# A change to a kernel

A Trainium2 kernel in raw Bass. Each change is traced through the code before it is run; then its result is given, and at the end why.

## The inputs

From the reference program:

~~~python
kernel_name = 'mk_adj_resnorm_d4_adj_128_c7d676'
~~~

The reference program's inputs, by name, type and shape:

~~~text
x: float32 [2708, 128]
adj: float32 [2708, 2708]
L0_gnn_W: float32 [128, 128]
L0_gnn_a: float32 [256, 1]
L1_gnn_W: float32 [128, 128]
L1_gnn_b: float32 [128]
L2_gnn_W: float32 [128, 128]
L2_gnn_a: float32 [64]
L3_gnn_msg_w: float32 [128, 256]
L3_gnn_msg_b: float32 [128]
L3_gnn_upd_w: float32 [128, 256]
L3_gnn_upd_b: float32 [128]
L3_gnn_ln_w: float32 [128]
L3_gnn_ln_b: float32 [128]
~~~

## The kernel

This version passes the check below. Parts that the changes do not touch are left out, as marked.

~~~python
from contextlib import ExitStack
import concourse.bass as bass
from concourse import mybir
F32 = mybir.dt.float32
BF16 = mybir.dt.bfloat16
I32 = mybir.dt.int32
U32 = mybir.dt.uint32
ALU = mybir.AluOpType
ACT = mybir.ActivationFunctionType
AX = mybir.AxisListType
P = 128
D = 128
HEADS, HD = 4, 32
SLOPE = 0.2
EPS = 1e-5
NEG_INF = 9.0e15
BANK = 512
NB = 22
SEGS = 8
SEG = 340
W2 = D + HEADS
RING = 8
ROWS = 2
EARLY = 4
FIRST = 5
AHEAD = 15
LATE = 14
TAIL = 7
TAIL1 = 6
TOP = 7
CAP = 4
EDGE = 2 * 64 + 65
LISTED = EDGE + 128
EW = LISTED + 128
GROUPS2 = [(0, 4), (4, 4), (8, 4), (12, 4), (16, 3), (19, 2), (21, 1)]
QUEUE3 = 6
MSLOTS = 10
SUMS = 7 - CAP
LEAD3 = 3
PAIRS = 11
PAIR, SECOND = 246, 120
OWN = (SECOND, PAIR - SECOND)
KM, KO = 14, 24
O1, O2, O3 = 2 * D + 1, D + HEADS, 3 * D
W3 = D
def wait_apart(eng, always, waits):
    waits = [(s, v if isinstance(v, int) else eng.to_reg(v)) for s, v in waits if not (isinstance(v, int) and v == 0)]
    eng.wait_ge(always, 1)
    for s, v in waits:
        eng.wait_ge(s, v)
class Steps:
    def __init__(self, eng, sem, per_call=0, always=None):
        self.eng, self.sem, self.per_call, self.always = eng, sem, per_call, always
        self.base, self.count = 0, 0
    def call(self, n):
        assert self.count in (0, self.per_call), self.count
        self.base, self.count = n * self.per_call, 0
    def done(self, instruction, apart=False):
        instruction.then_inc(self.sem, 1)
        self.count += 1
        if apart:
            wait_apart(self.eng, self.always, [(self.sem, self.base + self.count)])
        else:
            self.eng.wait_ge(self.sem, self.base + self.count)
def build(nc, x, xT, adj, adjT, w0, w0T, a0, w1T, b1, w2, w2T, a2, wsT, wdT, msg_b, u1T, u2T, upd_b, ln_w, ln_b, out):
    N = x.shape[0]
    LAST = N - P * (NB - 1)
    assert N == PAIR * (PAIRS - 1) + SECOND + P and 0 < LAST < P and SEGS * SEG >= N > (SEGS - 1) * SEG
    def dram(name, shape):
        return nc.dram_tensor(name, shape, F32).ap()
    near0 = dram("near0", (N, D))
    own1 = dram("own1", (N, O1))
    near2, near2f = dram("near2", (N, W2)), dram("near2f", (N, D))
    own2 = dram("own2", (N, O2))
    near3 = dram("near3", (N, W3))
    own3 = dram("own3", (N, O3))
    epem = [dram(f"e{c}", (N, 1)) for c in range(2)]
    sj = [dram(f"sj{c}", (N, 1)) for c in range(HEADS)]
    ctx = ExitStack()
    with ctx:
        def sb(name, shape, dt=F32, life=ctx):
            return life.enter_context(nc.sbuf_tensor(name, shape, dt))
        def sem(name):
            return ctx.enter_context(nc.semaphore(name))
        def flat(buffer, at, n, w):
            return buffer[:, :, :].rearrange("p a b -> p (a b)")[:, at:at + n * w].rearrange("p (n w) -> p n w", w=w)
        def rn(n):
            return P if n < NB - 1 else LAST
        chunks = [(c, min(BANK, N - c)) for c in range(0, N, BANK)]
        CH = len(chunks)
        def blocks_of(c):
            return list(range(4 * c, min(4 * c + 4, NB)))
        def mm(pe, dst, lhsT, rhs, start, stop):
            return pe.matmul(dst, lhsT, rhs, start=start, stop=stop, skip_group_check=True)
        ident, ones = sb("ident", [P, P]), sb("ones", [P, P])
        others, before = sb("others", [P, P]), sb("before", [P, P])
        owned = sb("owned", [P, NB])
        iota = sb("iota", [P, CAP * P])
        places = sb("places", [P, SEGS * 8])
        offs = sb("offs", [P, SEGS * 8])
        ecol = sb("ecol", [P, CAP])
        selz = sb("selz", [P, 4])
        eps = sb("eps", [P, 1])
        w0T_s, w0a, w1T_s = sb("w0T_s", [P, D]), sb("w0a", [P, D + 1]), sb("w1T_s", [P, D])
        w2c = sb("w2c", [P, D + 2 * HEADS])
        a0_s, a2_s = sb("a0_s", [P, 1]), sb("a2_s", [P, 2 * HEADS])
        w3c, u2T_s = sb("w3c", [P, 3 * D]), sb("u2T_s", [P, D])
        b1_b, b3_b = sb("b1_b", [P, D]), sb("b3_b", [P, 2 * D])
        lnw_b, lnb_b = sb("lnw_b", [P, D]), sb("lnb_b", [P, D])
        wa_sum, thr = sb("wa_sum", [P, 1]), sb("thr", [P, 1])
        flag = sb("flag", [P, 1], I32)
        X = sb("X", [P, NB, D])
        hwu = sb("hwu", [P, NB, W2])
        edges = sb("edges", [P, NB, 2 * SEGS * 8])
        lrow = sb("lrow", [P, NB])
        T8, diag = sb("T8", [P, NB, 8]), sb("diag", [P, NB])
        IX = sb("IX", [P, NB, TOP], I32)
        posf = sb("posf", [P, NB, TOP])
        uf = sb("uf", [P, 2, NB])
        u3 = sb("u3", [P, NB, 4], BF16)
        w3 = sb("w3", [P, NB, 32], BF16)
        zd = sb("zd", [P, NB, 2])
        ee = sb("ee", [P, 2, NB])
        emx, gm = sb("emx", [P, 2]), sb("gm", [2, 3])
        gsum = sb("gsum", [P, 2])
        nmx0 = sb("nmx0", [P, 1])
        wts = sb("wts", [P, 3, NB])
        dinv = sb("dinv", [P, 2, NB])
        rz0 = sb("rz0", [P, 2, NB])
        st6 = sb("st6", [P, 4, 6])
        mv = sb("mv", [P, NB, 2])
        std = sb("std", [P, NB])
        rstd = sb("rstd", [P, NB])
        nmr = sb("nmr", [P, NB])
        cnt = sb("cnt", [P, NB])
        negs = sb("negs", [P, NB])
        rowid = sb("rowid", [P, NB])
        wf = sb("wf", [P, 3, NB])
        WIX = sb("WIX", [P, NB], I32)
        rank = sb("rank", [P, 6, NB])
        bad, badv = sb("bad", [P, 8]), sb("badv", [P, 4, NB])
        bads = sb("bads", [P, 1])
        life = ExitStack()
        ring = sb("ring", [P, RING, N], life=life)
        binT = sb("binT", [P, 2, N], BF16, life=life)
        rows = sb("rows", [P, ROWS, N], life=life)
        xT_s = sb("xT_s", [P, NB * D], life=life)
        accT = sb("accT", [P, 2, BANK], life=life)
        tt = sb("tt", [P, 2, 4, D], life=life)
        xcT = sb("xcT", [P, 2, BANK], life=life)
        V64 = sb("V64", [P, 2, SEGS * 8], life=life)
        I64 = sb("I64", [P, 2, SEGS * 8], U32, life=life)
        pos8 = sb("pos8", [P, 2, 8], U32, life=life)
        j64 = sb("j64", [P, SEGS * 8], life=life)
        look = sb("look", [P, TOP, SEGS * 8], life=life)
        found = sb("found", [P, TOP], life=life)
        life.close()
        hw1 = xT_s[:, :].rearrange("p (n d) -> p n d", d=D)
        w2T_s = accT[:, 0, 0:D]
        zsb = xcT
        life = ExitStack()
        pd3 = sb("pd3", [P, NB, D], life=life)
        x3T = sb("x3T", [P, NB, P], life=life)
        layer2_life = ExitStack()
        G2 = sb("G2", [P, NB, D], life=layer2_life)
        sum2 = sb("sum2", [P, 2, 4, D], life=layer2_life)
        layer2_life.close()
        G3 = sb("G3", [P, QUEUE3, TOP + 1, D], life=life)
        Go = sb("Go", [P, 2, CAP, D], life=life)
        agg = sb("agg", [P, 2, D], life=life)
        msgo, aggS = sb("msgo", [P, 2, CAP, D], life=life), sb("aggS", [P, 2, 2 * P], life=life)
        hh, xb = sb("hh", [P, 2, D], life=life), sb("xb", [P, 2, D], life=life)
        t3, yo = sb("t3", [P, 2, D], life=life), sb("yo", [P, 2, 2, D], life=life)
        A = sb("A", [P, CAP, 2 * P], life=life)
        E2 = sb("E2", [P, NB, EW], life=life)
        more = sb("more", [P, 2, NB, SEGS * 8], life=life)
        M = sb("M", [P, MSLOTS, CAP * P], life=life)
        Mh = sb("Mh", [P, 2, CAP * P], life=life)
        listed = sb("listed", [P, CAP, EDGE], life=life)
        ownL = sb("ownL", [P, 2, CAP, D], life=life)
        entry, erow = sb("entry", [P, 11, CAP, 2], life=life), sb("erow", [P, 11, CAP], life=life)
        IO = sb("IO", [P, 11, CAP], I32, life=life)
        life.close()
        life = ExitStack()
        g_xT = sb("g_xT", [P, N], life=life)
        u1_b = sb("u1_b", [P, N], life=life)
        junk = sb("junk", [P, N], life=life)
        grows = sb("grows", [P, 4, N], life=life)
        cols = sb("cols", [P, 2, N], life=life)
        G = sb("G", [P, KO, W2], life=life)
        prodg = sb("prodg", [P, KO, D], life=life)
        zero = sb("zero", [1, P + BANK], life=life)
        a0g = sb("a0g", [P, 2], life=life)
        wag, wa1 = sb("wag", [P, 2, P], life=life), sb("wa1", [P, 2], life=life)
        xo = sb("xo", [P, D], life=life)
        Z, rz, gnmx = sb("Z", [P, HEADS], life=life), sb("rz", [P, HEADS], life=life), sb("gnmx", [P, HEADS], life=life)
        zz, ez, ge = sb("zz", [P, 4], life=life), sb("ez", [P, 2], life=life), sb("ge", [P, 2], life=life)
        dpos, dsum = sb("dpos", [P, 1], life=life), sb("dsum", [P, 1], life=life)
        t, t2 = sb("t", [P, D], life=life), sb("t2", [P, D], life=life)
        gst6, gmv, gstd, grstd = (sb("gst6", [P, 6], life=life), sb("gmv", [P, 2], life=life), sb("gstd", [P, 2], life=life),
                                  sb("grstd", [P, 1], life=life))
        xTb, hwm, o1 = sb("xTb", [P, P], life=life), sb("hwm", [P, D], life=life), sb("o1", [P, O1], life=life)
        in2, in3 = sb("in2", [P, O2], life=life), sb("in3", [P, O3], life=life)
        n3t, o3, yt = sb("n3t", [P, W3], life=life), sb("o3", [P, O3], life=life), sb("yt", [P, D], life=life)
        st6g, mvg = sb("st6g", [P, PAIRS, 6], life=life), sb("mvg", [P, NB, 2], life=life)
        stdg, rstdg = sb("stdg", [P, NB], life=life), sb("rstdg", [P, NB], life=life)
        tg, x2T = sb("tg", [P, PAIRS, D], life=life), sb("x2T", [P, PAIRS, D], life=life)
        life.close()
        GP = PAIRS
        own1_all = flat(grows, 0, NB, O1)
        n2t = flat(grows, NB * O1, NB, W2)
        o2t = flat(cols, 0, NB, O2)
        ps = ctx.enter_context(nc.psum_tensor("ps", [P, 8 * BANK], F32))
        def bank(b, at=0, width=BANK):
            return ps[:, b * BANK + at:b * BANK + at + width]
        acc = ps[:, 6 * BANK:6 * BANK + D]
        trn = ps[:, 6 * BANK + D:6 * BANK + 2 * D]
        prj = ps[:, 7 * BANK:8 * BANK]
        list_bank = ps[:, (8 - CAP) * BANK:8 * BANK].rearrange("p (k e) -> p k e", e=BANK)
        threes = [(q, min(3, GP - q)) for q in range(0, GP, 3)]
        def yps(g):
            return ps[:, 3 * g * BANK:3 * g * BANK + GP * D].rearrange("p (q d) -> p q d", d=D)
        def p2ps(c, m):
            at, w = (6 + c % 2) * BANK, D + 2 * HEADS
            return ps[:, at:at + m * w].rearrange("p (q w) -> p q w", w=w)
        s_const = sem("s_const")
        s_near = sem("s_near")
        s_w, s_x, s_w2, s_diag, s_xl = sem("s_w"), sem("s_x"), sem("s_w2"), sem("s_diag"), sem("s_xl")
        s_ring = [sem(f"s_ring{b}") for b in range(RING)]
        s_rows = [sem(f"s_rows{b}") for b in range(ROWS)]
        s_later = [sem(f"s_later{b}") for b in range(ROWS)]
        s_n2, s_n3, s_out = sem("s_n2"), sem("s_n3"), [sem("s_out_a"), sem("s_out_b")]
        s_g = [sem(f"s_g{b}") for b in range(8)]
        s_go = [sem("s_go_a"), sem("s_go_b")]
        k_set = sem("k_set")
        (p_wa, p_hw, p_e, p_ecol, p_gm, p_w2a) = (sem("p_wa"), sem("p_hw"), sem("p_e"), sem("p_ecol"),
                                                              sem("p_gm"), sem("p_w2a"))
        p_l0, p_z, p_sum, p_hw1, p_l1 = sem("p_l0"), sem("p_z"), sem("p_sum"), sem("p_hw1"), sem("p_l1")
        p_tail, p_t, p_xT, p_pr = sem("p_tail"), sem("p_t"), sem("p_xT"), sem("p_pr")
        p_rank, p_list, p_d = sem("p_rank"), sem("p_list"), sem("p_d")
        p_agg, p_opre, p_sums, p_nf = sem("p_agg"), sem("p_opre"), sem("p_sums"), sem("p_nf")
        c_hw, c_sg, c_w, c_hws, c_zs = sem("c_hw"), sem("c_sg"), sem("c_w"), sem("c_hws"), sem("c_zs")
        c_acc, c_std, c_x, c_xT, c_hw1, c_pr = sem("c_acc"), sem("c_std"), sem("c_x"), sem("c_xT"), sem("c_hw1"), sem("c_pr")
        c_neg, c_dinv, c_d = sem("c_neg"), sem("c_dinv"), sem("c_d")
        c_msg, c_msgo, c_aggS, c_h = sem("c_msg"), sem("c_msgo"), sem("c_aggS"), sem("c_h")
        v_few, v_set, v_wa, v_u3, v_w2a, v_e, v_w3 = (sem("v_few"), sem("v_set"), sem("v_wa"), sem("v_u3"), sem("v_w2a"),
                                                      sem("v_e"), sem("v_w3"))
        v_max, v_row, v_pos, v_rs, v_mv, v_nm = sem("v_max"), sem("v_row"), sem("v_pos"), sem("v_rs"), sem("v_mv"), sem("v_nm")
        v_rank, v_M, v_list, v_A, v_win, v_x3 = sem("v_rank"), sem("v_M"), sem("v_list"), sem("v_A"), sem("v_win"), sem("v_x3")
        v_h, v_out, v_s, v_pre, v_agg, v_opre = sem("v_h"), sem("v_out"), sem("v_s"), sem("v_pre"), sem("v_agg"), sem("v_opre")
        o_look, o_ix, o_g = sem("o_look"), sem("o_ix"), sem("o_g")
        s_bad, s_flag = sem("s_bad"), sem("s_flag")
        s_o1a, s_p2c, s_st2, s_st2o, s_yc, s_mvg, s_sg = (sem("s_o1a"), sem("s_p2c"), sem("s_st2"), sem("s_st2o"), sem("s_yc"),
                                                          sem("s_mvg"), sem("s_sg"))
        s_x2T, s_x2, s_x2c, s_p2, s_yT, s_c1 = sem("s_x2T"), sem("s_x2"), sem("s_x2c"), sem("s_p2"), sem("s_yT"), sem("s_c1")
        g_w, g_wa, g_was, g_wac, g_u, g_uc = sem("g_w"), sem("g_wa"), sem("g_was"), sem("g_wac"), sem("g_u"), sem("g_uc")
        g_in = {l: sem(f"g_in_{l}") for l in (1, 0, 2, 3)}
        g_dve = {l: sem(f"g_dve_{l}") for l in (1, 0, 2, 3)}
        g_act = {l: sem(f"g_act_{l}") for l in (0, 2, 3)}
        g_pe = {l: sem(f"g_pe_{l}") for l in (0, 2, 3)}
        g_st = {l: sem(f"g_st_{l}") for l in (1, 0, 2, 3)}
        g_rows = {l: sem(f"g_rows_{l}") for l in (0, 2, 3)}
        g_prod = {l: sem(f"g_prod_{l}") for l in (0, 2, 3)}
        g_acc = {l: sem(f"g_acc_{l}") for l in (0, 2, 3)}
        g_sj, g_sum, g_gelu, g_last = sem("g_sj"), sem("g_sum"), sem("g_gelu"), sem("g_last")
        block = ctx.enter_context(nc.Block())
        def apart(eng, *waits):
            wait_apart(eng, s_const, waits)
        def rows_of(it, h):
            return it * PAIR + h * SECOND
        def layer1_io(sp, r):
            for h in range(2):
                sp.dma_start(own1_all[:, h::2, :],
                             bass.AP(own1.tensor, rows_of(0, h) * O1, [[O1, P], [PAIR * O1, PAIRS], [1, O1]])).then_inc(s_o1a, 16)
            for g in range(2):
                sp.wait_ge(s_p2c, 8 * r + 4 * g + 4)
                for t_, table, w, stored in ((n2t, near2, W2, s_st2), (o2t, own2, O2, s_st2o)):
                    for h in range(2):
                        n = g * GP + (g * GP + h) % 2
                        count = len(range(n, (g + 1) * GP, 2))
                        sp.dma_start(bass.AP(table.tensor, rows_of(n // 2, h) * w, [[w, OWN[h]], [PAIR * w, count], [1, w]]),
                                     t_[0:OWN[h], n:(g + 1) * GP:2, :]).then_inc(stored, 16)
                    if g:
                        sp.dma_start(table[N - P + OWN[1]:N, :], t_[OWN[1]:P, NB - 1, :]).then_inc(stored, 16)
            sp.wait_ge(s_st2, 16 * 5 * (r + 1))
            sp.wait_ge(s_st2o, 16 * 5 * (r + 1))
        def layer1_act(act, r):
            for at, m in chunks:
                act.activation(g_xT[:, at:at + m], ps[:, at:at + m], ACT.Copy).then_inc(s_yc, 1)
            for g in range(2):
                act.wait_ge(s_mvg, 2 * r + g + 1)
                act.activation(stdg[:, g * GP:(g + 1) * GP], mvg[:, g * GP:(g + 1) * GP, 1], ACT.Sqrt,
                               bias=eps[:, 0:1]).then_inc(s_sg, 1)
                act.wait_ge(s_x2T, 2 * r + g + 1)
                if g:
                    act.wait_ge(s_p2, 8 * r + 4 * g)
                act.activation(x2T[:, :, :], yps(g), ACT.Copy).then_inc(s_x2c, 1)
                for c, (q, m) in enumerate(threes):
                    act.wait_ge(s_p2, 8 * r + 4 * g + c + 1)
                    src = p2ps(c, m)
                    n = g * GP + q
                    act.activation(n2t[:, n:n + m, :], src[:, :, 0:W2], ACT.Copy)
                    act.activation(o2t[:, n:n + m, D:O2], src[:, :, W2:W2 + HEADS], ACT.Copy).then_inc(s_p2c, 1)
        def layer1_pe(pe, r):
            pe.wait_ge(s_yc, len(chunks) * (r + 1))
            for g in range(2):
                for q in range(GP):
                    n = g * GP + q
                    start = rows_of(n // 2, n % 2)
                    last = pe.transpose(yps(g)[:, q, :], g_xT[:, start:start + P], ident[:, :])
                last.then_inc(s_yT, 1)
            for g in range(2):
                pe.wait_ge(s_x2, 2 * r + g + 1)
                for q in range(GP):
                    last = pe.transpose(yps(g)[:, q, :], o2t[:, g * GP + q, 0:D], ident[:, :])
                last.then_inc(s_x2T, 1)
                pe.wait_ge(s_x2c, 2 * r + g + 1)
                for c, (q, m) in enumerate(threes):
                    if 8 * r + 4 * g + c >= 2:
                        pe.wait_ge(s_p2c, 8 * r + 4 * g + c - 1)
                    for k in range(m):
                        last = mm(pe, p2ps(c, m)[:, k, :], x2T[:, q + k, :], w2c[:, :], True, True)
                    last.then_inc(s_p2, 1)
        def layer1_dve(dve, r):
            c1 = Steps(dve, s_c1)
            c1.base = r * 10
            for g in range(2):
                at = slice(g * GP, (g + 1) * GP)
                dve.wait_ge(s_yT, 2 * r + g + 1)
                dve.wait_ge(s_o1a, 32 * (r + 1))
                if g:
                    dve.wait_ge(s_x2, 2 * r + g)
                c1.done(dve.tensor_tensor(tg[:, :, :], yps(g), own1_all[:, at, D:2 * D], ALU.add))
                c1.done(dve.tensor_tensor(tg[:, :, :], tg[:, :, :], own1_all[:, at, 2 * D:O1].broadcast_to([P, GP, D]), ALU.mult))
                c1.done(dve.scalar_tensor_tensor(out=tg[:, :, :], in0=tg[:, :, :], scalar=0.0, in1=own1_all[:, at, 0:D],
                                                 op0=ALU.max, op1=ALU.add))
                for q in range(GP):
                    last = dve.bn_stats(st6g[:, q, :], tg[:, q, :])
                c1.done(last)
                for q in range(GP):
                    last = dve.bn_aggr(mvg[:, g * GP + q, :], st6g[:, q, :])
                last.then_inc(s_mvg, 1)
                dve.wait_ge(s_sg, 2 * r + g + 1)
                c1.done(dve.reciprocal(rstdg[:, at], stdg[:, at]))
                for q in range(GP):
                    n = g * GP + q
                    last = dve.tensor_scalar(o2t[:, n, 0:D], tg[:, q, :], mvg[:, n, 0:1], rstdg[:, n:n + 1], ALU.subtract,
                                             ALU.mult)
                last.then_inc(s_x2, 1)
            assert c1.count == 10
        TURNS = -(-N // KO)
        GTAIL = N - KO * (TURNS - 1)
        def general_if_needed(eng, path):
            eng.wait_ge(s_flag, 1)
            with eng.If(eng.value_load(flag[0:1, 0:1], min_val=0, max_val=1) > 0):
                path(eng)
        def every_block(eng, body):
            with eng.Fori(0, PAIRS) as it:
                for h in range(2):
                    body(it * 2 + h, it, h)
        def every_turn(eng, n, body):
            with eng.Fori(0, TURNS - 1) as c:
                body(n * TURNS + c, c * KO, KO)
            body(n * TURNS + (TURNS - 1), (TURNS - 1) * KO, GTAIL)
        DVE0 = dict(scores=10, weights=12, stats=15, normal=19, hw=22)
        DVE2 = dict(mask=2, stats=19, normal=21, table=23)
        DVE3 = dict(nf=1, stats=4, stats2=11, out=13)
        ACT0, ACT2, ACT3 = dict(p=1, std=2, xTb=3), dict(p=HEADS, std=HEADS + 1, xTb=HEADS + 2), dict(aT=1, h=2, std=3, std2=4)
        PE0, PE2, PE3 = dict(trn=1, prj=2, y=3), dict(trn=1, prj=2), dict(prj=1)
        def step(n, steps, name):
            return n * max(steps.values()) + steps[name]
        def head_step(n, hd, k):
            return n * DVE2["table"] + (DVE2["mask"] + 3 * hd + k)
        def general_sp(sp):
            for c in range(2):
                sp.dma_start(a0g[:, c:c + 1], a0[c * D:(c + 1) * D, :]).then_inc(g_w, 16)
            sp.dma_start(g_xT[:, :], xT).then_inc(g_w, 16)
            def own_rows(n, it, h, table, src):
                return table[bass.ds(rows_of(it, h), OWN[h]), :], src[0:OWN[h], :]
            def last_two(table, src):
                sp.dma_start(table[N - P + OWN[1]:N, :], src[OWN[1]:P, :]).then_inc(g_last, 16)
            def first(n, it, h):
                sp.dma_start(grows[:, 0, 0:N], adj[bass.ds(rows_of(it, h), P), :]).then_inc(g_in[1], 16)
                apart(sp, (g_dve[1], n * 3 + 3))
                sp.dma_start(*own_rows(n, it, h, epem[0], ge[:, 0:1])).then_inc(g_st[1], 16)
                sp.dma_start(*own_rows(n, it, h, epem[1], ge[:, 1:2])).then_inc(g_st[1], 16)
# ... lines 387 to 393 left out
            def turns(n, l, table, w):
                def one(m, at, K):
                    sp.dma_start(G[:, 0:K, 0:w], table[bass.ds(at, K), :].partition_broadcast(P)).then_inc(g_rows[l], 16)
                    apart(sp, (g_prod[l], m + 1))
                every_turn(sp, n, one)
            def layer0(n, it, h):
                start = rows_of(it, h)
                sp.dma_start(grows[:, 0, 0:N], adj[bass.ds(start, P), :]).then_inc(g_in[0], 16)
                sp.dma_start(cols[:, 0, :], adjT[bass.ds(start, P), :]).then_inc(g_in[0], 16)
                sp.dma_start(xo[:, :], x[bass.ds(start, P), :]).then_inc(g_in[0], 16)
                turns(n, 0, near0, D)
                apart(sp, (g_dve[0], step(n, DVE0, "hw")))
                sp.dma_start(*own_rows(n, it, h, own1, o1[:, :])).then_inc(g_st[0], 16)
                apart(sp, (g_pe[0], step(n, PE0, "y")))
# ... lines 408 to 418 left out
            def layer2(n, it, h):
                start = rows_of(it, h)
                sp.dma_start(cols[:, 0, :], adj[bass.ds(start, P), :]).then_inc(g_in[2], 16)
                sp.dma_start(in2[:, :], own2[bass.ds(start, P), :]).then_inc(g_in[2], 16)
                for c in range(HEADS):
                    sp.dma_start(u1_b[:, :], sj[c].rearrange("n a -> (n a)").partition_broadcast(P)).then_inc(g_sj, 16)
                    apart(sp, (g_dve[2], head_step(n, c, 1)))
                turns(n, 2, near2, W2)
                apart(sp, (g_dve[2], step(n, DVE2, "table")))
                sp.dma_start(*own_rows(n, it, h, near3, n3t[:, :])).then_inc(g_st[2], 16)
                sp.dma_start(*own_rows(n, it, h, own3, o3[:, :])).then_inc(g_st[2], 16)
# ... lines 430 to 434 left out
            def layer3(n, it, h):
                start = rows_of(it, h)
                sp.dma_start(grows[:, 0, 0:N], adj[bass.ds(start, P), :]).then_inc(g_in[3], 16)
                sp.dma_start(in3[:, :], own3[bass.ds(start, P), :]).then_inc(g_in[3], 16)
                turns(n, 3, near3, W3)
                apart(sp, (g_dve[3], step(n, DVE3, "out")))
                sp.dma_start(*own_rows(n, it, h, out, yt[:, :])).then_inc(g_st[3], 16)
# ... lines 442 to 450 left out
            def layer0(n, it, h):
                act.wait_ge(g_dve[0], step(n, DVE0, "scores"))
                act.activation(grows[:, 1, 0:N], grows[:, 1, 0:N], ACT.Exp, bias=gnmx[:, 0:1], accum_out=Z[:, 0:1]).then_inc(g_act[0], 1)
                act.wait_ge(g_dve[0], step(n, DVE0, "stats"))
                act.activation(gstd[:, 1:2], dsum[:, :], ACT.Sqrt)
                act.activation(gstd[:, 0:1], gmv[:, 1:2], ACT.Sqrt, bias=eps[:, 0:1]).then_inc(g_act[0], 1)
                act.wait_ge(g_pe[0], step(n, PE0, "trn"))
                act.activation(xTb[:, :], trn, ACT.Copy).then_inc(g_act[0], 1)
# ... lines 459 to 461 left out
            def layer2(n, it, h):
                for c in range(HEADS):
                    act.wait_ge(g_dve[2], head_step(n, c, 3))
                    act.activation(grows[:, c, 0:N], grows[:, c, 0:N], ACT.Exp, bias=gnmx[:, c:c + 1],
                                   accum_out=Z[:, c:c + 1]).then_inc(g_act[2], 1)
                act.wait_ge(g_dve[2], step(n, DVE2, "stats"))
                act.activation(gstd[:, 0:1], gmv[:, 1:2], ACT.Sqrt, bias=eps[:, 0:1]).then_inc(g_act[2], 1)
                act.wait_ge(g_pe[2], step(n, PE2, "trn"))
                act.activation(xTb[:, :], trn, ACT.Copy).then_inc(g_act[2], 1)
            every_block(act, layer2)
            def layer3(n, it, h):
                def gelu(m, at, K):
                    act.wait_ge(g_sum, m + 1)
                    act.activation(prodg[:, 0:K, :], prodg[:, 0:K, :], ACT.Gelu).then_inc(g_gelu, 1)
# ... lines 476 to 496 left out
            def sums(n, l, transposed):
                mm(pe, acc, zero[0:1, 0:P], zero[0:1, P:P + D], True, False)
                def one(m, at, K):
                    pe.wait_ge(g_prod[l], m + 1)
                    for k in range(K):
                        a, b = (prodg[:, k, :], ident[:, :]) if transposed else (ident[:, :], prodg[:, k, :])
                        last = mm(pe, acc, a, b, False, K == GTAIL and k == K - 1)
                    last.then_inc(g_acc[l], 1)
                every_turn(pe, n, one)
            def layer0(n, it, h):
                pe.wait_ge(g_dve[0], step(n, DVE0, "weights"))
                sums(n, 0, False)
                pe.wait_ge(g_dve[0], step(n, DVE0, "normal"))
                pe.transpose(trn, o1[:, 0:D], ident[:, :]).then_inc(g_pe[0], 1)
                pe.wait_ge(g_act[0], step(n, ACT0, "xTb"))
                mm(pe, prj[:, 0:D], xTb[:, :], w1T_s[:, :], True, True).then_inc(g_pe[0], 1)
                pe.wait_ge(g_dve[0], step(n, DVE0, "hw"))
                for at, m in chunks:
                    last = mm(pe, ps[:, at:at + m], hwm[:, :], cols[:, 0, at:at + m], False, False)
                last.then_inc(g_pe[0], 1)
            every_block(pe, layer0)
            layer1_pe(pe, 0)
            def layer2(n, it, h):
                pe.wait_ge(g_dve[2], head_step(n, HEADS - 1, 3))
                sums(n, 2, False)
                pe.wait_ge(g_dve[2], step(n, DVE2, "normal"))
                pe.transpose(trn, o3[:, 0:D], ident[:, :]).then_inc(g_pe[2], 1)
                pe.wait_ge(g_act[2], step(n, ACT2, "xTb"))
                mm(pe, prj[:, 0:3 * D], xTb[:, :], w3c[:, :], True, True).then_inc(g_pe[2], 1)
            every_block(pe, layer2)
            def layer3(n, it, h):
                pe.wait_ge(g_in[3], n * 32 + 32)
                sums(n, 3, True)
                pe.wait_ge(g_act[3], step(n, ACT3, "aT"))
                mm(pe, prj[:, 0:D], xTb[:, :], u2T_s[:, :], True, True).then_inc(g_pe[3], 1)
# ... lines 532 to 557 left out
            def turns(n, l, product):
                def one(m, at, K):
                    dve.wait_ge(g_rows[l], m * 16 + 16)
                    product(m, at, K).then_inc(g_prod[l], 1)
                    dve.wait_ge(g_acc[l], m + 1)
                every_turn(dve, n, one)
            def stats(steps, src):
                steps.done(dve.bn_stats(gst6[:, :], src), True)
                steps.done(dve.bn_aggr(gmv[:, :], gst6[:, :]))
# ... lines 567 to 639 left out
                def message(m, at, K):
                    dve.tensor_tensor(prodg[:, 0:K, :], G[:, 0:K, 0:D], mine[:, D:2 * D].unsqueeze(1).broadcast_to([P, K, D]),
                                      ALU.add).then_inc(g_sum, 1)
                    dve.wait_ge(g_gelu, m + 1)
                    return dve.tensor_tensor(prodg[:, 0:K, :], prodg[:, 0:K, :],
                                             grows[:, 0, bass.ds(at, K)].unsqueeze(2).broadcast_to([P, K, D]), ALU.mult)
# ... lines 646 to 665 left out
        def in_first(j):
            return 16 * (j // RING + 1)
        def in_layer0(j):
            b = j % RING
            if j >= NB - RING:
                return 16 * loads_a[b]
            return 16 * (loads_a[b] + len(range(j, NB - RING, RING)))
        def in_layer1(j):
            b = j % RING
            return 16 * (loads_a[b] + loads_0[b] + j // RING)
        def in_rows(n):
            return 16 * (n // ROWS + 1)
        def quarter(c):
            return slice(32 * (c % 4), 32 * (c % 4) + 32), 6 + c // 4
        def own_columns(n):
            return slice(n * P, n * P + rn(n))
        SLOTS = CH + 4
        MAIN0 = NB - TAIL
        MAIN1 = NB - TAIL1
        def z_until(p):
            return min(NB, p + 1 + max(0, p - (MAIN0 - (TAIL + 1))))
# ... lines 687 to 694 left out
            def load_ring(j):
                sp.dma_start(ring[0:rn(j), j % RING, :], adjT[j * P:j * P + rn(j), :]).then_inc(s_ring[j % RING], 16)
            def load_rows(n):
                if n >= ROWS:
                    sp.wait_ge(v_row, n - ROWS + 1)
                sp.dma_start(rows[0:rn(n), n % ROWS, :], adj[n * P:n * P + rn(n), :]).then_inc(s_rows[n % ROWS], 16)
# ... lines 701 to 744 left out
        def _(pool):
# ... lines 746 to 749 left out
            pool.iota(iota[:, :], pattern=[[1, CAP * P]], base=0, channel_multiplier=0,
                      allow_small_or_imprecise_dtypes=True).then_inc(k_set, 1)
            pool.iota(places[:, :], pattern=[[1, SEGS * 8]], base=0, channel_multiplier=0,
                      allow_small_or_imprecise_dtypes=True).then_inc(k_set, 1)
            pool.iota(offs[:, :], pattern=[[SEG, SEGS], [0, 8]], base=0, channel_multiplier=0,
                      allow_small_or_imprecise_dtypes=True).then_inc(k_set, 1)
            pool.iota(ecol[:, :], pattern=[[P, CAP]], base=1, channel_multiplier=1,
# ... lines 757 to 774 left out
            def all_begun(so_far):
                if so_far:
                    pool.wait_ge(o_g, so_far)
            def gather(dst, table, index, signal):
                pool.indirect_dma_start(out=dst, out_offset=None, in_=table,
                                        in_offset=bass.IndirectOffsetOnAxis(ap=index, axis=0), engine_sem=o_g).then_inc(signal, 16)
# ... lines 781 to 791 left out
            for n in range(NB):
# ... lines 793 to 803 left out
                lk.base = n * 9
                lk.done(pool.tensor_tensor(look[0:r, :, :], places[0:r, :].unsqueeze(1).broadcast_to([r, TOP, SEGS * 8]),
                                           posf[0:r, n, :].unsqueeze(2).broadcast_to([r, TOP, SEGS * 8]), ALU.subtract))
                lk.done(pool.tensor_scalar(look[0:r, :, :], look[0:r, :, :], 0.0, None, ALU.is_equal))
                lk.done(pool.tensor_tensor(look[0:r, :, :], look[0:r, :, :],
                                           edges[0:r, n, 0:SEGS * 8].unsqueeze(1).broadcast_to([r, TOP, SEGS * 8]), ALU.mult))
                for width in (32, 16, 8, 4, 2):
                    lk.done(pool.tensor_tensor(look[0:r, :, 0:width], look[0:r, :, 0:width], look[0:r, :, width:2 * width], ALU.add))
# ... lines 812 to 819 left out
            for g in range(NG3):
# ... lines 821 to 825 left out
                for n in (2 * g, 2 * g + 1):
                    if n < LEAD3:
                        pool.wait_ge(c_d, len(GROUPS2))
                    else:
                        pool.wait_ge(v_agg, n - LEAD3 + 1)
                    for k in range(TOP):
                        gather(G3[0:rn(n), n % QUEUE3, k, :], near3[:, :], IX[0:rn(n), n, k:k + 1], s_g[n % QUEUE3])
        @block.scalar
        def _(act):
# ... lines 835 to 854 left out
            def scale_hw(p):
                j = NB - 1 - p
                act.activation(hwu[0:rn(j), j, 0:D], hwu[0:rn(j), j, 0:D], ACT.Copy, scale=wts[0:rn(j), 0, j:j + 1]).then_inc(c_hws, 1)
            def sign0(p):
                j = NB - 1 - p
                act.wait_ge(s_ring[j % RING], in_layer0(j))
                if p >= 2:
                    act.wait_ge(p_z, p - 1)
                act.activation(binT[0:rn(j), p % 2, :], ring[0:rn(j), j % RING, :], ACT.Sign).then_inc(c_sg, 1)
# ... lines 864 to 869 left out
            def acc_copy(past, c, func):
                at, m = chunks[c]
                act.wait_ge(p_tail, past + c + 1)
                if c >= 2:
                    act.wait_ge(p_t, past + c - 1)
                act.activation(accT[:, c % 2, 0:m], ps[:, at:at + m], func).then_inc(c_acc, 1)
            def deviations(past, c):
                b = blocks_of(c)
                act.wait_ge(v_mv, past + c + 1)
                act.activation(std[:, b[0]:b[-1] + 1], mv[:, b[0]:b[-1] + 1, 1], ACT.Sqrt, bias=eps[:, 0:1]).then_inc(c_std, 1)
            def normal(past, c):
                act.wait_ge(v_nm, past + c + 1)
                for q, n in enumerate(blocks_of(c)):
                    last = act.activation(X[0:rn(n), n, :], tt[0:rn(n), c % 2, q, :], ACT.Identity, bias=nmr[0:rn(n), n:n + 1],
                                          scale=rstd[0:rn(n), n:n + 1])
                last.then_inc(c_x, 1)
            def transposed_copy(past, c, free, per_chunk):
                act.wait_ge(p_xT, past + c + 1)
                if c >= 2:
                    act.wait_ge(free, per_chunk * (c - 1))
                m = chunks[c][1]
                act.activation(xcT[:, c % 2, 0:m], bank(c, 0, m), ACT.Copy).then_inc(c_xT, 1)
            def projected1(c):
                act.wait_ge(p_hw1, c + 1)
                act.wait_ge(v_rs, 2)
                for q, n in enumerate(blocks_of(c)):
                    scale = dinv[0:rn(n), 1, n:n + 1] if n < AHEAD else 1.0
                    last = act.activation(hw1[0:rn(n), n, :], bank(c, q * D, D)[0:rn(n), :], ACT.Copy, scale=scale)
                last.then_inc(c_hw1, 1)
            def scaled_late():
                act.wait_ge(v_rs, 3)
                act.activation(dinv[:, 0, AHEAD:NB], dinv[:, 0, AHEAD:NB], ACT.Sqrt, bias=ones[:, 0:1]).then_inc(c_dinv, 1)
                act.wait_ge(v_rs, 4)
                act.wait_ge(c_hw1, CH)
                for n in range(AHEAD, NB):
                    last = act.activation(hw1[0:rn(n), n, :], hw1[0:rn(n), n, :], ACT.Copy, scale=dinv[0:rn(n), 1, n:n + 1])
                last.then_inc(c_hw1, 1)
# ... lines 907 to 931 left out
            def projected2(c):
                b = blocks_of(c)
                act.wait_ge(p_pr, c + 1)
                full = [n for n in b if n < NB - 1]
                last = act.activation(hwu[:, full[0]:full[-1] + 1, 0:D],
                                      bank(6 + c % 2, 0, len(full) * D).rearrange("p (q w) -> p q w", w=D), ACT.Copy)
                if NB - 1 in b:
                    last = act.activation(hwu[0:LAST, NB - 1, 0:D], bank(6 + c % 2, len(full) * D, D)[0:LAST, :], ACT.Copy)
                last.then_inc(c_pr, 1)
# ... lines 941 to 950 left out
            def deviations2(g):
                first, count = GROUPS2[g]
                b = slice(first, first + count)
                act.wait_ge(v_mv, 2 * CH + g + 1)
                act.activation(std[:, b], mv[:, b, 1], ACT.Sqrt, bias=eps[:, 0:1]).then_inc(c_std, 1)
# ... lines 956 to 967 left out
            def messages(n):
                act.wait_ge(v_pre, n + 1)
                at = G3[0:rn(n), n % QUEUE3, :, :]
                act.activation(at, at, ACT.Gelu).then_inc(c_msg, 1)
            def messages_listed(g):
                act.wait_ge(v_opre, g + 1)
                act.activation(msgo[:, g % 2, :, :], msgo[:, g % 2, :, :], ACT.Gelu).then_inc(c_msgo, 1)
            def aggregated(g):
                act.wait_ge(p_agg, 2 * g + 2)
                if g >= 2:
                    act.wait_ge(p_nf, g - 1)
                act.activation(aggS[:, g % 2, 0:P + rn(2 * g + 1)], bank(SUMS, 0, P + rn(2 * g + 1)), ACT.Copy).then_inc(c_aggS, 1)
            def features(g):
                act.wait_ge(p_nf, g + 1)
                if g:
                    act.wait_ge(v_h, g)
                act.activation(hh[:, :, :], bank(g % 3).rearrange("p (b w) -> p b w", w=2 * D)[:, :, D:2 * D], ACT.Gelu).then_inc(c_h, 1)
            def deviations3(g, first=0, last=2):
                for k in range(first, last):
                    act.wait_ge(v_mv, 2 * CH + len(GROUPS2) + 2 * g + k + 1)
                    act.activation(std[:, 2 * g:2 * g + 2], mv[:, 2 * g:2 * g + 2, 1], ACT.Sqrt, bias=eps[:, 0:1]).then_inc(c_std, 1)
# ... lines 989 to 1004 left out
        def _(pe):
# ... lines 1006 to 1034 left out
            def share0(j, c):
                at, m = chunks[c]
                return mm(pe, ps[:, at:at + m], hwu[0:rn(j), j, 0:D], ring[0:rn(j), j % RING, at:at + m], j == NB - 1, j == 0)
            def weight_sums(p):
                j = NB - 1 - p
                pe.wait_ge(c_sg, NB + p + 1)
                for c, (at, m) in enumerate(chunks):
                    to, b = quarter(c)
                    last = mm(pe, bank(b, 0, m)[to, :], w3[0:rn(j), j, :], binT[0:rn(j), p % 2, at:at + m], p == 0, p == NB - 1)
                last.then_inc(p_z, 1)
# ... lines 1045 to 1057 left out
            def tail0(c):
                for j in range(TAIL - 1, -1, -1):
                    if c == 0:
                        pe.wait_ge(c_hws, NB - j)
                        pe.wait_ge(s_ring[j % RING], in_layer0(j))
                    last = share0(j, c)
                last.then_inc(p_tail, 1)
            def sums_by_rows(past, c):
                pe.wait_ge(c_acc, past + c + 1)
                for q, n in enumerate(blocks_of(c)):
                    last = pe.transpose(bank(c, q * D, D)[0:rn(n), :], accT[:, c % 2, q * P:q * P + rn(n)], ident[:, :])
                last.then_inc(p_t, 1)
            def by_columns(past, c):
                pe.wait_ge(c_x, past + c + 1)
                for q, n in enumerate(blocks_of(c)):
                    last = pe.transpose(bank(c, q * P, rn(n)), X[0:rn(n), n, :], ident[0:rn(n), 0:rn(n)])
                last.then_inc(p_xT, 1)
            def project1(c):
                pe.wait_ge(c_xT, c + 1)
                for q, n in enumerate(blocks_of(c)):
                    at = bank(c, q * D, D)[0:rn(n), :]
                    mm(pe, at, xcT[:, c % 2, q * P:q * P + rn(n)], w1T_s[:, :], True, False)
                    last = mm(pe, at, ones[0:1, 0:rn(n)], b1_b[0:1, :], False, True)
                last.then_inc(p_hw1, 1)
            def share1(j, c):
                at, m = chunks[c]
                last = mm(pe, ps[:, at:at + m], hw1[0:rn(j), j, :], ring[0:rn(j), j % RING, at:at + m], j == 0, False)
                if j // 4 == c:
                    last = mm(pe, ps[:, j * P:j * P + rn(j)], hw1[0:rn(j), j, :], ident[0:rn(j), 0:rn(j)], False, j == NB - 1)
                return last
            done1 = set()
            def shares1_until(k):
                pe.wait_ge(c_hw1, k + 1)
                for j in range(min(4 * k + 4, RING - 1)):
                    for c in range(k + 1):
                        if (j, c) not in done1:
                            done1.add((j, c))
                            last = share1(j, c)
                    if k == CH - 1:
                        last.then_inc(p_l1, 1)
# ... lines 1098 to 1126 left out
            def tail1(c):
                for j in range(MAIN1, NB):
                    if c == 0:
                        pe.wait_ge(s_ring[j % RING], in_layer1(j))
                    last = share1(j, c)
                last.then_inc(p_tail, 1)
            def project2(c):
                pe.wait_ge(c_xT, CH + c + 1)
                if c >= 2:
                    pe.wait_ge(c_pr, c - 1)
                for q, n in enumerate(blocks_of(c)):
                    last = mm(pe, bank(6 + c % 2, q * D, D)[0:rn(n), :], xcT[:, c % 2, q * P:q * P + rn(n)], w2c[:, 0:D], True, True)
                last.then_inc(p_pr, 1)
# ... lines 1140 to 1152 left out
            def lists(g):
                pe.wait_ge(v_M, g + 1)
                if g:
                    pe.wait_ge(v_list, g)
                w = LISTED if g else EDGE
                for k in range(CAP):
                    for i in range(2):
                        n = 2 * g + i
                        last = mm(pe, list_bank[:, k, 0:w], M[0:rn(n), n % MSLOTS, k * P:(k + 1) * P], E2[0:rn(n), n, 0:w], i == 0, i == 1)
                last.then_inc(p_list, 1)
# ... lines 1163 to 1184 left out
            def own_shares(g):
                if g >= 3:
                    pe.wait_ge(c_h, g - 2)
                if g < NG3 - 1:
                    last = mm(pe, bank(g % 3), ident[:, :], E2[:, 2 * g:2 * g + 2, EDGE:EW], True, True)
                else:
                    for i in range(2):
                        n = 2 * g + i
                        last = mm(pe, bank(g % 3, i * 2 * D, 2 * D)[0:rn(n), :], ident[0:rn(n), 0:rn(n)], E2[0:rn(n), n, EDGE:EW], i == 0, True)
                last.then_inc(p_pr, 1)
            def own_shares_listed():
                for k in range(CAP):
                    for n in range(2):
                        last = mm(pe, bank(3, k * D, D), M[:, n, k * P:(k + 1) * P], E2[:, n, EDGE:LISTED], n == 0, n == 1)
                last.then_inc(p_opre, 1)
            def aggregate_listed(g):
                r = rn(2 * g + 1)
                pe.wait_ge(c_msgo, g + 1)
                pe.wait_ge(v_A, g + 1)
                if g:
                    pe.wait_ge(c_aggS, g)
                for k in range(CAP):
                    last = mm(pe, bank(SUMS, 0, P + r), msgo[:, g % 2, k, :], A[:, k, 0:P + r], k == 0, False)
                last.then_inc(p_sums, 1)
            def aggregate(n):
                r = rn(n)
                pe.wait_ge(v_agg, n + 1)
                mm(pe, bank(SUMS, n % 2 * P, r), agg[0:r, n % 2, :], ident[0:r, 0:r], False, n % 2 == 1).then_inc(p_agg, 1)
            def new_features(g):
                pe.wait_ge(c_aggS, g + 1)
                for i in range(2):
                    n = 2 * g + i
                    at = bank(g % 3, (2 * i + 1) * D, D)[0:rn(n), :]
                    last = mm(pe, at, aggS[:, g % 2, i * P:i * P + rn(n)], u2T_s[:, :], False, True)
                last.then_inc(p_nf, 1)
# ... lines 1220 to 1240 left out
        def _(dve):
# ... lines 1242 to 1275 left out
            def segment(n, s):
                return rows[0:rn(n), n % ROWS, s * SEG:min((s + 1) * SEG, N)]
            def places_of(n, s):
                dve.wait_ge(v_max, n * SEGS + s + 1)
                return dve.max_index(I64[0:rn(n), n % 2, 8 * s:8 * s + 8], V64[0:rn(n), n % 2, 8 * s:8 * s + 8], segment(n, s))
            def extract_segment(n, s):
                if s == 0:
                    if n < EARLY:
                        dve.wait_ge(s_rows[n % ROWS], in_rows(n))
                    else:
                        dve.wait_ge(s_later[n % ROWS], in_rows(n - EARLY))
                    own = rows[0:rn(n), n % ROWS, own_columns(n)]
                    few.done(dve.tensor_tensor(own, own, others[0:rn(n), 0:rn(n)], ALU.mult))
                dve.max(V64[0:rn(n), n % 2, 8 * s:8 * s + 8], segment(n, s)).then_inc(v_max, 1)
                if s:
                    places_of(n, s - 1)
            def extract_rest(n):
                r = rn(n)
                V, places8 = V64[0:r, n % 2, :], pos8[0:r, n % 2, :]
                places_of(n, SEGS - 1).then_inc(v_row, 1)
                few.done(dve.max(T8[0:r, n, :], V))
                dve.scalar_tensor_tensor(out=j64[0:r, :], in0=V, scalar=0.0, in1=ones[0:r, 0:SEGS * 8], op0=ALU.is_gt, op1=ALU.mult,
                                         accum_out=cnt[0:r, n:n + 1])
                dve.tensor_reduce(dinv[0:r, 0, n:n + 1], V, AX.X, ALU.add)
                few.done(dve.max_index(places8, T8[0:r, n, :], V))
                few.done(dve.memset(T8[0:r, n, TOP:8], -1.0))
                dve.match_replace(edges[0:r, n, SEGS * 8:2 * SEGS * 8], T8[0:r, n, :], V, 0.0)
                dve.tensor_tensor(edges[0:r, n, 0:SEGS * 8], I64[0:r, n % 2, :], offs[0:r, :], ALU.add)
                dve.tensor_copy(posf[0:r, n, :], places8[:, 0:TOP]).then_inc(v_pos, 1)
            def extract(first, last):
                for piece in range(first, last):
                    n, s = divmod(piece, SEGS + 1)
                    if s < SEGS:
                        extract_segment(n, s)
                    else:
                        extract_rest(n)
            BLOCK = SEGS + 1
# ... lines 1313 to 1344 left out
            def row_sums(blocks):
                dve.tensor_tensor(dinv[:, 0, blocks], dinv[:, 0, blocks], diag[:, blocks], ALU.add).then_inc(v_rs, 1)
            def row_scales(blocks, k):
                dve.wait_ge(c_dinv, k)
                dve.reciprocal(dinv[:, 1, blocks], dinv[:, 0, blocks]).then_inc(v_rs, 1)
# ... lines 1350 to 1352 left out
            def stats(c):
                for q, n in enumerate(blocks_of(c)):
                    last = dve.bn_stats(st6[0:rn(n), q, :], tt[0:rn(n), c % 2, q, :])
                few.done(last)
                for q, n in enumerate(blocks_of(c)):
                    last = dve.bn_aggr(mv[0:rn(n), n, :], st6[0:rn(n), q, :])
                last.then_inc(v_mv, 1)
            def scales(past, c):
                b = slice(blocks_of(c)[0], blocks_of(c)[-1] + 1)
                dve.wait_ge(c_std, past + c + 1)
                few.done(dve.reciprocal(rstd[:, b], std[:, b]))
                dve.scalar_tensor_tensor(out=nmr[:, b], in0=mv[:, b, 0], scalar=-1.0, in1=rstd[:, b], op0=ALU.mult,
                                         op1=ALU.mult).then_inc(v_nm, 1)
# ... lines 1366 to 1402 left out
            dve.wait_ge(v_pos, NB)
            past8 = edges[:, :, SEGS * 8:2 * SEGS * 8]
            few.done(dve.tensor_scalar(more[:, 0, :, :], past8, 0.0, None, ALU.is_gt))
            few.done(dve.tensor_tensor_scan(more[:, 1, :, :].rearrange("p n k -> p (n k)"),
                                           ones[:, 0:1].broadcast_to([P, NB * SEGS * 8]),
                                           more[:, 0, :, :].rearrange("p n k -> p (n k)"), 0.0, ALU.mult, ALU.add))
            few.done(dve.tensor_copy(rank[:, 0, :], more[:, 1, :, SEGS * 8 - 1]))
            dve.tensor_copy(rank[:, 1, 0:1], rank[:, 0, 0:1])
            dve.tensor_tensor(rank[:, 1, 1:NB], rank[:, 0, 1:NB], rank[:, 0, 0:NB - 1], ALU.subtract).then_inc(v_rank, 1)
            dve.wait_ge(s_diag, 32)
            dve.wait_ge(o_ix, NB)
            few.done(dve.tensor_copy(T8[:, :, TOP], diag[:, :]))
            few.done(dve.tensor_copy(wf[:, 0, :], IX[:, :, 0]))
            dve.tensor_tensor(wf[:, 1, :], diag[:, :], T8[:, :, 0], ALU.is_ge)
# ... lines 1417 to 1421 left out
            dve.wait_ge(p_l1, MAIN1)
            dve.tensor_copy(E2[:, :, 0:2 * SEGS * 8], edges[:, :, :])
            few.done(dve.tensor_copy(E2[:, :, EDGE - 1], lrow[:, :]))
            for c in range(CH):
# ... lines 1426 to 1431 left out
            few.done(dve.tensor_tensor(badv[:, 3, :], rank[:, 3, :], rank[:, 0, :], ALU.subtract))
            few.done(dve.tensor_tensor(more[:, 1, :, :], more[:, 1, :, :], badv[:, 3, :].unsqueeze(2).broadcast_to([P, NB, SEGS * 8]), ALU.add))
            few.done(dve.tensor_tensor(E2[:, :, 2 * SEGS * 8:3 * SEGS * 8], more[:, 1, :, :], more[:, 0, :, :], ALU.mult))
            def normal2(g, first, count):
                r, b = rn(first), slice(first, first + count)
# ... lines 1437 to 1451 left out
            def rows_to_list(g):
                for n in (2 * g, 2 * g + 1):
                    few.done(dve.tensor_scalar(Mh[:, n % 2, :], iota[:, :], rank[:, 3, n:n + 1], None, ALU.is_lt))
                    last = dve.scalar_tensor_tensor(out=M[:, n % MSLOTS, :], in0=iota[:, :], scalar=rank[:, 2, n:n + 1], in1=Mh[:, n % 2, :],
                                                    op0=ALU.is_ge, op1=ALU.mult)
                last.then_inc(v_M, 1)
            def take_list(g):
                dve.wait_ge(p_list, g + 1)
                w = SEGS * 8
                here, chosen = Mh[:, 0, 0:CAP * w].rearrange("p (k w) -> p k w", w=w), Mh[:, 1, :].rearrange("p (k i w) -> p k i w", i=2, w=w)
                few.done(dve.tensor_copy(listed[:, :, :], list_bank[:, :, 0:EDGE]))
# ... lines 1463 to 1470 left out
            def list_to_rows(g):
                if g:
                    dve.wait_ge(p_sums, g)
                for k in range(CAP):
                    last = dve.tensor_scalar(A[:, k, :], iota[:, 0:2 * P], erow[:, g, k:k + 1], entry[:, g, k, 1:2], ALU.is_equal, ALU.mult)
                last.then_inc(v_A, 1)
# ... lines 1477 to 1531 left out
            def own_parts(q):
                b = blocks_of(q)
                dve.wait_ge(p_pr, CH + q + 1)
                at = (4 + q % 2 * 2) * BANK
                for first, m, r in [(b[0], 4, P)] if q < CH - 1 else [(b[0], 1, P), (b[1], 1, LAST)]:
                    n, to = slice(first, first + m), at + (first - b[0]) * 2 * D
                    last = dve.tensor_tensor(E2[0:r, n, EDGE:EW], ps[0:r, to:to + m * 2 * D].rearrange("p (q w) -> p q w", w=2 * D),
                                             b3_b[0:r, :].unsqueeze(1).broadcast_to([r, m, 2 * D]), ALU.add)
                last.then_inc(v_s, 1)
            def listed_before_gelu(g):
                dve.wait_ge(s_go[g % 2], 16 * CAP * (g // 2 + 1))
                if g >= 2:
                    dve.wait_ge(p_sums, g - 1)
                if g:
                    own = ownL[:, g % 2, :, :]
                else:
                    dve.wait_ge(p_opre, 1)
                    own = bank(3, 0, CAP * D).rearrange("p (k d) -> p k d", d=D)
                dve.tensor_tensor(msgo[:, g % 2, :, :], Go[:, g % 2, :, :], own, ALU.add).then_inc(v_opre, 1)
            def before_gelu(n):
                r, q = rn(n), n % QUEUE3
                own = bank(n // 2 % 3, n % 2 * 2 * D, D)[0:r, :]
                dve.wait_ge(p_pr, 2 * CH + n // 2 + 1)
                dve.tensor_tensor(G3[0:r, q, TOP, :], pd3[0:r, n, 0:D], own, ALU.add)
                dve.wait_ge(s_g[q], past2[q] + 16 * TOP * (n // QUEUE3 + 1))
                dve.tensor_tensor(G3[0:r, q, 0:TOP, :], G3[0:r, q, 0:TOP, :], own.unsqueeze(1).broadcast_to([r, TOP, D]),
                                  ALU.add).then_inc(v_pre, 1)
            def aggregate(n):
                r, at = rn(n), G3[0:rn(n), n % QUEUE3, :, :]
                dve.wait_ge(c_msg, n + 1)
                few.done(dve.tensor_tensor(at, at, T8[0:r, n, :].unsqueeze(2).broadcast_to([r, TOP + 1, D]), ALU.mult))
                if n >= 2:
                    dve.wait_ge(p_agg, n - 1)
                dve.tensor_reduce(agg[0:r, n % 2, :], at.rearrange("p k d -> p d k"), AX.X, ALU.add).then_inc(v_agg, 1)
# ... lines 1566 to 1597 left out
def kernel(**inputs):
# ... lines 1599 to 1603 left out
    D = a["x"].shape[1]
# ... lines 1605 to 1615 left out
    for name, value in laid.items():
        v = _np.ascontiguousarray(value)
        arrays[f"in_{name}_dram"] = v
        args[name] = nc.dram_tensor(f"in_{name}_dram", v.shape, _mybir.dt.from_np(v.dtype), kind="ExternalInput").ap()
    args["out"] = nc.dram_tensor("out_0_dram", a["x"].shape, _mybir.dt.float32, kind="ExternalOutput").ap()
# ... lines 1621 to 1624 left out
~~~

## The check

Each version is built for the chip and then run in the instruction-level simulator with its race detector on. The run must end, and the outputs must be finite and agree with the reference within bounds. A version can fail by a data race, a semaphore race, a deadlock, NaN or inf, wrong values, a read of memory that it has not written, or a refusal by the build. The simulator fills memory that was never written with NaN and refuses most reads of bytes that still belong to an earlier tile. The race detector takes semaphore waits and drains, with what follows from them, as order. Queue order serves between TensorE's matmuls and transposes, except in the row-tile case below; on another engine it does not order a compute instruction's write after an earlier compute instruction's read, whatever the distance. It also counts as data races, when nothing orders them, two engines on one PSUM bank and 32-partition quadrant, reads included; two matmuls from different row tiles of one tiling mode into one bank and quadrant; and two Pool instructions in which different Q7 cores both read or both write the same 16 partitions, the cores being counted from each operand's start partition. A wait on an engine's compute instruction covers its earlier compute instructions. Most reads of SBUF or PSUM bytes last written under another tensor's name are refused, padding included.

## Change 1, to the kernel above

~~~diff
--- before.py
+++ after.py
@@ -19,14 +19,14 @@
 SEGS = 8
 SEG = 340
 W2 = D + HEADS
-RING = 8
+RING = 9
 ROWS = 2
 EARLY = 4
 FIRST = 5
 AHEAD = 15
 LATE = 14
 TAIL = 7
-TAIL1 = 6
+TAIL1 = 5
 TOP = 7
 CAP = 4
 EDGE = 2 * 64 + 65
@@ -165,15 +165,19 @@
         G2 = sb("G2", [P, NB, D], life=layer2_life)
         sum2 = sb("sum2", [P, 2, 4, D], life=layer2_life)
         layer2_life.close()
-        G3 = sb("G3", [P, QUEUE3, TOP + 1, D], life=life)
         Go = sb("Go", [P, 2, CAP, D], life=life)
         agg = sb("agg", [P, 2, D], life=life)
         msgo, aggS = sb("msgo", [P, 2, CAP, D], life=life), sb("aggS", [P, 2, 2 * P], life=life)
         hh, xb = sb("hh", [P, 2, D], life=life), sb("xb", [P, 2, D], life=life)
         t3, yo = sb("t3", [P, 2, D], life=life), sb("yo", [P, 2, 2, D], life=life)
         A = sb("A", [P, CAP, 2 * P], life=life)
+        sb("to_ring_4", [P, 4 * N - 2 * NB * D - 40 * D], life=life)
         E2 = sb("E2", [P, NB, EW], life=life)
-        more = sb("more", [P, 2, NB, SEGS * 8], life=life)
+        G3 = sb("G3", [P, QUEUE3, TOP + 1, D], life=life)
+        sb("to_rows", [P, (RING + 1) * N - 4 * N - NB * EW - QUEUE3 * (TOP + 1) * D], life=life)
+        ranks_life = ExitStack()
+        more = sb("more", [P, 2, NB, SEGS * 8], life=ranks_life)
+        ranks_life.close()
         M = sb("M", [P, MSLOTS, CAP * P], life=life)
         Mh = sb("Mh", [P, 2, CAP * P], life=life)
         listed = sb("listed", [P, CAP, EDGE], life=life)
~~~

### Trace

1. The hunks in order.
 - Hunk 1: `RING` 8→9 (`ring`, `s_ring`, slots `j % RING`, `in_first`, `in_layer0`, `in_layer1`, `shares1_until`). `TAIL1` 6→5 (`MAIN1`, `tail1`, the `p_l1` wait before `E2`).
 - Hunk 2: `G3` moves behind `E2`. `Go` to `A` move down. Fillers `to_ring_4` and `to_rows` appear. `more` gets a closed life, so `M` shares its bytes.

2. Space, in 4-byte words per partition. N = 2460+120+128 = 2708, LAST = 20.
 - Ring life: ring 24372, binT 2708, rows 5416, xT_s 2816, accT+tt+xcT 3072, small ones 791. Total 39175.
 - General life: about 36700. Layer-3 life is added up in step 3.
 - Persistent buffers: X 2816, hwu 2904, edges 2816, the rest about 4603. Total 13139.
 - Sum 52314 words = 209256 bytes. The Trainium skill's SBUF page leaves 224−16 KiB, about 208 KiB, so about 3500 bytes remain. About 70 buffers rounded up by under 32 bytes each cost at most about 2.2 KB. It fits.
 - The semaphores listed number about 155.

3. Layout of the third life.
 - pd3 and x3T: 0..5632. G2 5632..8448, sum2 ..9472.
 - Go 5632, agg 6656, msgo 6912, aggS 7936, hh 8448, xb 8704, t3 8960, yo 9216, A 9728..10752; 5120 words = 40·D.
 - `to_ring_4` = 10832−5632−5120 = 80, positive; E2 starts at 10832 = 4N and ends at 20710 (22·449).
 - G3 20710..26854. `to_rows` = 27080−26854 = 226, so `more` and M start at 10N, where rows begin.
 - more ..29896, M ..32200, Mh ..33224, listed ..33996, ownL ..35020, then entry, erow and IO to 35196.

4. Does `E2` hit a live ring slot? `MAIN1` = 17, so tail blocks 17..21 use slots 8,0,1,2,3. E2 lies in slots 4..7 (word 20710 is below 8N = 21664), whose last blocks are 13..16. `dve.wait_ge(p_l1, MAIN1)` waits for 17 shares. Padding can only push E2 later, and 954 words are spare before slot 8. Closed for PE's reads.

5. Does `p_l1` still count right? At k=5 `range(min(4 * k + 4, RING - 1))` gives j=0..7, eight increments. At k=1 it takes j=0..7, which `c_hw1` ≥ 2 covers (blocks 0..7). `j == 0` starts each bank first. Blocks 8..16 are in omitted lines, which cannot be checked. `in_layer1(8)` adds 0 loads and j=9 adds 1. `TAIL` = 7 slots fit in 9.

6. `more` over rows: DVE waits `v_pos` for NB. The last rows read, `places_of`, precedes waited `few` steps, and the row DMAs were awaited. If padding puts `more` a few bytes into binT, binT's PE reads belong to layer 0, long before `p_l1` 17. No race.

7. M over `more`: the last printed reader is the product into `E2[:, :, 2 * SEGS * 8:3 * SEGS * 8]`, under `few.done`. `rows_to_list` is defined after it, so its M writes follow a completed read. PE reads M only after `v_M`.

8. Mh and listed now cover hw1 blocks 0..11, whose shares fall before `p_l1` 17. ownL, entry, erow and IO reach hw1 blocks 11..21, of which `tail1` reads 17..21. `take_list` waits `p_list`. `lists` writes banks 4..7, among them chunk banks 4 and 5 of the layer-1 sums, so it can come only after `tail1`; a wait on that PE instruction covers earlier ones. The exact writer of ownL is omitted.

9. A sits in ring slot 3, tail block 21. `list_to_rows` uses `erow`, made after the `p_list` wait, so `tail1` is over. A is clear of sum2 (9472).

10. Could a `Go` gather overwrite G2 while layer 2 reads it? The `Go` gather lines are omitted, and only the G3 gathers show `pool.wait_ge(c_d, len(GROUPS2))`. If Go gathers from near3 like G3, its rows exist only after every block's layer 2, which consumed G2 and sum2. msgo follows `s_go`; agg follows `c_msg`; hh follows `p_nf`. The data dependence orders them, subject to that unseen wait.

11. G3 now covers the end of slot 7, slot 8 and binT. Its first gathers wait `c_d` = 7, after `tail1`, so block 17 in slot 8 is consumed. Its reads stay within `0:rn(n)`, with row TOP written by DVE before Gelu.

12. Deadlock: one more slot lets SP load sooner. j=21 needs share 12 instead of 13, and the late scaling at `AHEAD` = 15 still lies below `MAIN1` = 17. The printed waits form no new cycle.

13. Forecast: no fault is established. The riskiest new access is Go over G2, ordered by layer 3's dependence on all of layer 2; E2 over slots 4..7 is closed for PE's reads by `dve.wait_ge(p_l1, MAIN1)`. The remaining risk is an omitted wait, showing as a data race. A pass is expected.

Verdict before the run: it passes the check (chance of passing: 80 in 100).

### Result

The version passed the check. It also gave the right result on a Trainium2 chip.

## Why change 1 passed

A near version failed with a data race:

~~~text
RaceCondition: Single-core race (core 0)
WRITE(binT) without proper synchronization with prior op READ(more) which is DVE instruction #686, but this WRITE is only synchronized with DVE instructions through #684.
Prior Instruction I-6271 : DVE TensorScalarPtr wait:S[v_few]>=121 out=[dt.float32@more_set+1408:[[2816, 128], [1, 1408]]] in=[dt.float32@ones_set:[[128, 128], [0, 1408]], 0, dt.float32@more_set:[[2816, 128], [1, 1408]]] op0=AluOpType.mult reverse0=False op1=AluOpType.add reverse1=False apply_transpose=False is_tensor_scalar_addr=False is_scalar_tensor_tensor=True is_tensor_tensor_scan=True negate_second_output=False  update:S[v_few]++1
[cut]
~~~

From that version to this one:

~~~diff
--- before.py
+++ after.py
@@ -27,5 +27,5 @@
 LATE = 14
 TAIL = 7
-TAIL1 = 6
+TAIL1 = 5
 TOP = 7
 CAP = 4
@@ -166,5 +166,4 @@
         sum2 = sb("sum2", [P, 2, 4, D], life=layer2_life)
         layer2_life.close()
-        G3 = sb("G3", [P, QUEUE3, TOP + 1, D], life=life)
         Go = sb("Go", [P, 2, CAP, D], life=life)
         agg = sb("agg", [P, 2, D], life=life)
@@ -173,6 +172,11 @@
         t3, yo = sb("t3", [P, 2, D], life=life), sb("yo", [P, 2, 2, D], life=life)
         A = sb("A", [P, CAP, 2 * P], life=life)
+        sb("to_ring_4", [P, 4 * N - 2 * NB * D - 40 * D], life=life)
         E2 = sb("E2", [P, NB, EW], life=life)
-        more = sb("more", [P, 2, NB, SEGS * 8], life=life)
+        G3 = sb("G3", [P, QUEUE3, TOP + 1, D], life=life)
+        sb("to_rows", [P, (RING + 1) * N - 4 * N - NB * EW - QUEUE3 * (TOP + 1) * D], life=life)
+        ranks_life = ExitStack()
+        more = sb("more", [P, 2, NB, SEGS * 8], life=ranks_life)
+        ranks_life.close()
         M = sb("M", [P, MSLOTS, CAP * P], life=life)
         Mh = sb("Mh", [P, 2, CAP * P], life=life)
~~~

The easiest place to break is `more`. Its first write follows `dve.wait_ge(v_pos, NB)` and comes before `dve.wait_ge(p_l1, MAIN1)`, so it needs bytes that this wait alone frees. Of the buffers there that are large enough, only `rows` qualifies, since the extraction has finished with it.

With `to_rows` = 226 words, unpadded `more` starts at 20710 + 6144 + 226 = 27080 = 10N, just where binT ends.

The near version also had `RING` at 9 but kept the old order. There `more` started at 5632 + 6144 + 5120 + 9878 = 26774, while binT held 24372..27080. The first 306 words of `more` lay in binT. The message names this pair: the scan reads `more`, and a binT write is ordered only through DVE #684, not #686. The writer's own line is not named; likely it is a Relu copy on ScalarE.

The old order was safe at `RING` 8, because rows began at 24372 and 26774..29590 lay inside them.

The near version's E2 (16896..26774) also covered slots 7 and 8, which tail blocks 16 and 17 use at `TAIL1` 6. That hazard is not run by itself. Here E2 stays in slots 4..7 behind `MAIN1` = 17.

The overlap rule comes from the code's layout. That it must be ordered comes from the message and the check.

The trace in hindsight. The forecast was right. Steps 3 and 4 decided it: `more` and M start at 10N, and E2 sits in slots 4..7.

Step 6 is false on binT: "long before `p_l1` 17. No race". `more` is written before that wait, so it guards nothing there. Reads by PE were considered, but binT's writes were not; the near message shows a binT write unordered with a read of `more`. The result settles that the actual placement is clean.

Step 2's "about 36700" recounts to 36568, still below 39175; its other totals hold.

Steps 5, 8, 10 and 11 rested partly on left-out lines; step 10's Go wait is a guess. The pass settles these for the simulator, and the chip run gave the right result.

To carry over. When a deeper ring shifts buffers that share its bytes, recompute each overlay's start in words and find the wait before its first write. A buffer written before the ring's release must lie wholly in bytes that are unused or that an earlier wait or drain, with what follows from it, has freed.
